# A change to a kernel

A Trainium2 kernel in raw Bass. Each change is traced through the code before it is run; then its result is given, and at the end why.

## The inputs

The reference program's inputs, by name, type and shape:

~~~text
x: float32 [10000, 128]
adj: float32 [10000, 10000]
L0_gnn_item_feat: float32 [10000, 128]
L0_gnn_W_item: float32 [128, 128]
L0_gnn_b_item: float32 [128]
L0_gnn_W_user: float32 [128, 128]
L0_gnn_b_user: float32 [128]
L0_ffn_Wg: float32 [128, 8]
L0_ffn_bg: float32 [8]
L0_ffn_bias: float32 [8]
L0_ffn_W1: float32 [8, 128, 256]
L0_ffn_b1: float32 [8, 256]
L0_ffn_W2: float32 [8, 256, 128]
L0_ffn_b2: float32 [8, 128]
~~~

## The kernel

This version passes the check below. Parts that the changes do not touch are left out, as marked.

~~~python
from contextlib import ExitStack
import concourse.bass as bass
from concourse import mybir
F32 = mybir.dt.float32
F32R = mybir.dt.float32r
U32 = mybir.dt.uint32
ALU = mybir.AluOpType
ACT = mybir.ActivationFunctionType
P = 128
N = 10000
D = 128
E = 8
H = 256
HC = E * H // P
BLOCK = 512
FULL = N // BLOCK
LAST = N - FULL * BLOCK
BLOCKS = FULL + 1
Q = 4
assert LAST > 0 and BLOCK == Q * P and LAST % (2 * Q) == 0
TILES = -(-N // P)
CHUNKS = [3] * 23 + [2] * 5
CH = len(CHUNKS)
FIRST = [sum(CHUNKS[:c]) for c in range(CH + 1)]
RING = 4
AHEAD_HI, AHEAD_LO = 3, 2
assert sum(CHUNKS) == TILES and CH % RING == 0
GROUPS = -(-TILES // 4)
HR = 4
ITEMS = HR - 1
H_AHEAD = 3
QUARTER = HC * P // 4
EPS = 1e-5
TURN_X1, TURN_LN, GATE, TURN_C, TURN_X, USER = 5, 13, 19, 28, 60, 70
LAYER1 = [30 + round(4.08 * k) for k in range(HC)]
LAYER2 = [s + 9 for s in LAYER1]
RESULT = LAYER2[-1] - TILES
W1_AT = 8
LOAD_X, LOAD_XT = 12, 23
assert LAYER1[-1] - TILES < TURN_LN and RESULT + 1 < LAYER2[0] and LAYER1[-1] < 2 * TILES
C_ID, C_WU, C_WG, C_B1, C_BU, C_IOTA, C_END = 0, 128, 256, 264, 280, 281, 313
S_WI, S_B2, S_BG, S_BIAS, S_END = 0, 128, 256, 288, 320
def chunk_of(slot):
    return next(c for c in range(CH) if slot < FIRST[c + 1])
def width(b):
    return LAST if isinstance(b, int) and b == BLOCKS - 1 else BLOCK
def build(nc, adjT, adjT_last, itemT, x, x_last, xT, xT_last, w1, w2, consts, item_bias, selectors, start,
          outT, outT_last):
    with ExitStack() as ctx:
        def sb(name, shape, dt=F32):
            return ctx.enter_context(nc.sbuf_tensor(name, shape, dt))
        def ps(name):
            return ctx.enter_context(nc.psum_tensor(name, [P, BLOCK], F32))
        def sem(name):
            return ctx.enter_context(nc.semaphore(name))
        raw = sb("raw", [P, RING, max(CHUNKS) * BLOCK])
        adj_hi = sb("adj_hi", [P, RING, max(CHUNKS) * BLOCK], F32R)
        adj_lo = sb("adj_lo", [P, RING, max(CHUNKS) * BLOCK], F32R)
        h_hi = sb("h_hi", [P, TILES, D], F32R)
        h_lo = sb("h_lo", [P, TILES, D], F32R)
        w1_hi = sb("w1_hi", [P, HC * P], F32R)
        w1_lo = sb("w1_lo", [P, HC * P], F32R)
        w2_sb = sb("w2_sb", [P, HC * P])
        cst = sb("cst", [P, C_END])
        gate_bias = sb("gate_bias", [P, Q, E])
        wg_hi = sb("wg_hi", [P, E], F32R)
        wg_lo = sb("wg_lo", [P, E], F32R)
        select = sb("select", [2 * E, E, P], F32R)
        b2_hi = sb("b2_hi", [2 * E, D], F32R)
        b2_lo = sb("b2_lo", [2 * E, D], F32R)
        rows = sb("rows", [P, Q, D])
        cols = sb("cols", [P, BLOCK])
        xT_sb = sb("xT_sb", [P, BLOCK])
        x1T = sb("x1T", [P, BLOCK])
        x1T_old = sb("x1T_old", [P, BLOCK])
        out_sb = sb("out_sb", [P, BLOCK])
        w1_raw = [x1T_old, out_sb, x1T, cols]
        ln_hi = sb("ln_hi", [P, BLOCK], F32R)
        ln_lo = sb("ln_lo", [P, BLOCK], F32R)
        pre = sb("pre", [P, 2, BLOCK])
# ... lines 81 to 93 left out
        egap = sb("egap", [P, Q])
        den = sb("den", [P, Q])
        wt = sb("wt", [P, 2, Q])
        hot = sb("hot", [P, 2, Q, E])
        comb = sb("comb", [P, Q, E])
        comb_hi = sb("comb_hi", [P, Q, E], F32R)
        comb_two = sb("comb_two", [P, Q, 2 * E])
        combT = sb("combT", [2 * E, BLOCK], F32R)
        ident = cst[:, C_ID:C_ID + P]
        wuT = cst[:, C_WU:C_WU + D]
        wg = cst[:, C_WG:C_WG + E]
        b1 = cst[:, C_B1:C_B1 + HC]
        b_user = cst[:, C_BU:C_BU + 1]
        iota = cst[:, C_IOTA:C_IOTA + Q * E].rearrange("p (q e) -> p q e", q=Q)
        wiT = xT_sb[:, S_WI:S_WI + D]
        b2_raw = xT_sb[0:2 * E, S_B2:S_B2 + D]
        bg = xT_sb[:, S_BG:S_BG + Q * E].rearrange("p (q e) -> p q e", q=Q)
        bias = xT_sb[:, S_BIAS:S_BIAS + Q * E].rearrange("p (q e) -> p q e", q=Q)
        item_bc = hid_sb[:, ITEMS, :]
        acc = ps("acc")
        y = ps("y")
        hid = [ps(f"hid{i}") for i in range(2)]
        wgt = [ps(f"wgt{i}") for i in range(2)]
        turn_a = ps("turn_a")
        turn_b = ps("turn_b")
        const_loaded = sem("const_loaded")
        item_loaded = [sem(f"item_loaded{i}") for i in range(ITEMS)]
        w1_loaded = sem("w1_loaded")
        w2_loaded = sem("w2_loaded")
        select_made = sem("select_made")
        small_made = sem("small_made")
        half_made = sem("half_made")
        h_made = sem("h_made")
        h_full = sem("h_full")
        h_hi_made = sem("h_hi_made")
        h_lo_made = sem("h_lo_made")
        w_hi_made = sem("w_hi_made")
        w_lo_made = sem("w_lo_made")
        raw_loaded = [sem(f"raw_loaded{i}") for i in range(RING)]
        hi_ready = sem("hi_ready")
        lo_ready = sem("lo_ready")
# ... lines 135 to 160 left out
        comb_turned = sem("comb_turned")
        combT_ready = sem("combT_ready")
# ... lines 163 to 170 left out
        ROUTER_STEPS = 11
        SMALL = 5
        CONSTS = 4
        def upto(b, age, per, i):
            return b * per + (i + 1 - age * per)
        block = ctx.enter_context(nc.Block())
        @block.sync
        def _(sp):
            def of(full, last, b):
                if isinstance(b, int) and b == BLOCKS - 1:
                    return last
                return full[bass.ds(b, 1)].rearrange("a p n -> (a p) n")
            def load_items(g):
                if g >= ITEMS:
                    sp.wait_ge(h_made, g - ITEMS + 1)
                n = min(4, TILES - 4 * g) * P
                sp.dma_start(hid_sb[:, g % ITEMS, 0:n], itemT[:, 4 * g * P:4 * g * P + n])\
                  .then_inc(item_loaded[g % ITEMS], 16)
            def load_adj(b, c):
                w = width(b)
                sp.dma_start(raw[:, c % RING, 0:CHUNKS[c] * w],
                             of(adjT, adjT_last, b)[:, FIRST[c] * w:FIRST[c + 1] * w])\
                  .then_inc(raw_loaded[c % RING], 16)
            def load_x(b):
                w = width(b)
                if not (isinstance(b, int) and b == 0):
                    sp.wait_ge(ln_turned, b)
                sp.dma_start(rows[0:w // Q, :, :].rearrange("p q d -> p (q d)"), of(x, x_last, b))\
                  .then_inc(x_loaded, 16)
            def load_xT(b):
                w = width(b)
                if isinstance(b, int) and b == 0:
                    sp.wait_ge(h_full, GROUPS)
                else:
                    sp.wait_ge(x1_ready, b)
                sp.dma_start(xT_sb[:, 0:w], of(xT, xT_last, b)).then_inc(xT_loaded, 16)
            def store(b, age):
                w = width(b - age)
                sp.wait_ge(out_ready, b - (age - 1))
                sp.dma_start(of(outT, outT_last, b - age), out_sb[:, 0:w]).then_inc(out_stored, 16)
            def iteration(b, adj, next_adj, old):
                for c in range(CH):
                    if c + RING < CH and adj:
                        sp.wait_ge(lo_ready, upto(b, 0, CH, c))
                        load_adj(b, c + RING)
                    elif c + RING >= CH and next_adj:
                        sp.wait_ge(lo_ready, upto(b, 0, CH, c))
                        load_adj(b + 1, c + RING - CH)
                    if adj and c == LOAD_X:
                        load_x(b)
                    if adj and c == LOAD_XT:
                        load_xT(b)
                    if old and c == chunk_of(RESULT) + 3:
                        store(b, 2)
                    if isinstance(b, int) and b == 0:
                        for g in range(ITEMS, GROUPS):
                            if c == chunk_of(max(4 * (g - ITEMS - H_AHEAD), 0)):
                                load_items(g)
            sp.dma_start(xT_sb[:, 0:S_END], start).then_inc(const_loaded, 16)
            sp.dma_start(cst[:, :], consts).then_inc(const_loaded, 16)
            load_items(0)
            sp.dma_start(item_bc, item_bias).then_inc(const_loaded, 16)
            sp.dma_start(pre[0:2 * E, :, :].rearrange("p a b -> p (a b)"), selectors).then_inc(const_loaded, 16)
            load_adj(0, 0)
            load_items(1)
            load_items(2)
            for c in range(1, RING):
                load_adj(0, c)
            for i in range(4):
                sp.dma_start(w1_raw[i][:, :], w1[:, i * QUARTER:(i + 1) * QUARTER]).then_inc(w1_loaded, 16)
            sp.dma_start(w2_sb[:, :], w2).then_inc(w2_loaded, 16)
            iteration(0, True, True, False)
            iteration(1, True, True, False)
            with sp.Fori(2, BLOCKS - 2) as b:
                iteration(b, True, True, True)
            iteration(BLOCKS - 2, True, True, True)
            iteration(BLOCKS - 1, True, False, True)
            store(BLOCKS, 2)
            store(BLOCKS + 1, 2)
            sp.wait_ge(out_stored, 16 * BLOCKS)
        @block.tensor
        def _(pe):
            def product(out, hi, lo, m_hi, m_lo, start, stop):
                pe.matmul(out, hi, m_hi, start=start, stop=False)
                pe.matmul(out, hi, m_lo, start=False, stop=False)
                return pe.matmul(out, lo, m_hi, start=False, stop=stop)
            def make_h(g):
                if g == 0:
                    pe.wait_ge(const_loaded, 16 * CONSTS)
                if g >= 2:
                    pe.wait_ge(h_full, g - 1)
                pe.wait_ge(item_loaded[g % ITEMS], 16 * (g // ITEMS + 1))
                for t in range(min(4, TILES - 4 * g)):
                    mm = pe.matmul(hid[g % 2][:, t * D:(t + 1) * D], hid_sb[:, g % ITEMS, t * P:(t + 1) * P], wiT,
                                   start=True, stop=True)
                mm.then_inc(h_made, 1)
            def turn(out, source, rows_in, done):
                for q in range(Q):
                    mm = pe.transpose(out(q), source(q), ident[0:rows_in, 0:rows_in])
                mm.then_inc(done, 1)
            def adj_tile(b, t):
                w = width(b)
                c = chunk_of(t)
                i = t - FIRST[c]
                if isinstance(b, int) and b == 0 and t % 4 == 0:
                    pe.wait_ge(h_hi_made, t // 4 + 1)
                    pe.wait_ge(h_lo_made, t // 4 + 1)
                if i == 0:
                    pe.wait_ge(hi_ready, upto(b, 0, CH, c))
                    pe.wait_ge(lo_ready, upto(b, 0, CH, c))
                at = slice(i * w, (i + 1) * w)
                mm = product(acc[:, 0:w], h_hi[:, t, :], h_lo[:, t, :],
                             adj_hi[:, c % RING, at], adj_lo[:, c % RING, at],
                             start=(t == 0), stop=(t == TILES - 1))
                if i == CHUNKS[c] - 1:
                    mm.then_inc(chunk_used, 1)
            def gate(b, age):
                u = width(b - age) // Q
                pe.wait_ge(ln_lo_made, upto(b, age, 1, 0))
                for q in range(Q):
                    mm = product(turn_a[0:u, q * E:(q + 1) * E], ln_hi[:, q * u:(q + 1) * u],
                                 ln_lo[:, q * u:(q + 1) * u], wg_hi[:, :], wg_lo[:, :], start=True, stop=True)
                mm.then_inc(gate_done, 1)
            def layer1(b, age, k):
                w = width(b - age)
                if k == 0:
                    pe.wait_ge(w_lo_made, 4)
                if k >= 2:
                    pe.wait_ge(pre_ready, upto(b, age, HC, k - 2))
                at = slice(k * P, (k + 1) * P)
                product(hid[k % 2][:, 0:w], w1_hi[:, at], w1_lo[:, at], ln_hi[:, 0:w], ln_lo[:, 0:w],
                        start=True, stop=True).then_inc(hid_done, 1)
            def spread_weights(b, age, e):
                w = width(b - age)
                if e == 0:
                    pe.wait_ge(combT_ready, upto(b, age, 1, 0))
                if e >= 2:
                    pe.wait_ge(hid_ready, upto(b, age, HC, 2 * e - 3))
                pe.matmul(wgt[e % 2][:, 0:w], select[:, e, :], combT[:, 0:w],
                          start=True, stop=True).then_inc(wgt_done, 1)
            def layer2(b, age, k):
                w = width(b - age)
                if k == 0:
                    if not (isinstance(b, int) and b == 1):
                        pe.wait_ge(out_ready, upto(b, 2, 1, 0))
                    pe.matmul(y[:, 0:w], b2_hi[:, :], combT[:, 0:w], start=True, stop=False)
                    pe.matmul(y[:, 0:w], b2_lo[:, :], combT[:, 0:w], start=False, stop=False)
                pe.wait_ge(hid_ready, upto(b, age, HC, k))
                pe.matmul(y[:, 0:w], w2_sb[:, k * P:(k + 1) * P], hid_sb[:, k % HR, 0:w],
                          start=False, stop=(k == HC - 1)).then_inc(hid_used, 1)
            def iteration(b, adj, prev, old):
                w = width(b)
                u = width(b - 1) // Q
                for s in range(TILES):
                    if isinstance(b, int) and b == 0 and s % 4 == 0 and s // 4 + H_AHEAD < GROUPS:
                        make_h(s // 4 + H_AHEAD)
                    if prev and s == TURN_X1:
                        pe.wait_ge(x1_ready, upto(b, 1, 1, 0))
                        turn(lambda q: turn_a[0:u, q * D:(q + 1) * D],
                             lambda q: x1T[:, q * u:(q + 1) * u], P, x1_turned)
                    if prev and s == TURN_LN:
                        pe.wait_ge(x1_normed, upto(b, 1, 1, 0))
                        turn(lambda q: turn_b[:, q * u:(q + 1) * u], lambda q: rows[0:u, q, :], u, ln_turned)
                    if prev and s == GATE:
                        gate(b, 1)
                    if prev and s == TURN_C:
                        pe.wait_ge(comb_ready, upto(b, 1, 1, 0))
                        turn(lambda q: turn_b[0:2 * E, q * u:(q + 1) * u],
                             lambda q: comb_two[0:u, q, :], u, comb_turned)
                    for age in (1, 2):
                        slot = s + (age - 1) * TILES
                        for k in range(HC):
                            if (prev, old)[age - 1] and slot == LAYER1[k]:
                                layer1(b, age, k)
                                if k % 2 == 0:
                                    spread_weights(b, age, k // 2)
                            if (prev, old)[age - 1] and slot == LAYER2[k]:
                                layer2(b, age, k)
                    if adj and s == TURN_X:
                        pe.wait_ge(x_normed, upto(b, 0, 1, 0))
                        turn(lambda q: turn_a[:, q * (w // Q):(q + 1) * (w // Q)],
                             lambda q: rows[0:w // Q, q, :], w // Q, x_turned)
                    if adj and s == USER:
                        pe.wait_ge(xcols_ready, upto(b, 0, 1, 0))
                        pe.matmul(acc[:, 0:w], wuT, cols[:, 0:w], start=False, stop=False)
                    if adj:
                        if s == 0 and prev:
                            pe.wait_ge(acc_read, upto(b, 1, 1, 0))
                        adj_tile(b, s)
                if adj:
                    pe.drain().then_inc(acc_done, 1)
            for g in range(H_AHEAD):
                make_h(g)
            iteration(0, True, False, False)
            pe.wait_ge(small_made, SMALL)
            pe.wait_ge(select_made, 1)
            pe.wait_ge(w2_loaded, 16)
            iteration(1, True, True, False)
            with pe.Fori(2, BLOCKS - 1) as b:
# ... lines 370 to 374 left out
        def _(act):
            def copy(out, in_):
                return act.activation(out, in_, ACT.Copy)
            def hi(b, c):
                act.wait_ge(raw_loaded[c % RING], b * (16 * CH // RING) + 16 * (c // RING + 1))
                if not (isinstance(b, int) and b == 0 and c < RING):
                    act.wait_ge(chunk_used, b * CH + (c - RING + 1))
                n = CHUNKS[c] * width(b)
                copy(adj_hi[:, c % RING, 0:n], raw[:, c % RING, 0:n]).then_inc(hi_ready, 1)
            def h_hi_part(g):
                n = min(4, TILES - 4 * g)
                act.wait_ge(h_full, g + 1)
                copy(h_hi[:, 4 * g:4 * g + n, :].rearrange("p t d -> p (t d)"),
                     pre[:, g % 2, 0:n * D]).then_inc(h_hi_made, 1)
            def normalise(source, i, u, done):
                for q in range(Q):
                    last = act.activation(rows[0:u, q, :], source(q), ACT.Identity,
                                          bias=shift[0:u, i, q:q + 1], scale=rstd[0:u, i, q:q + 1])
                last.then_inc(done, 1)
            def relu_hidden(b, age, k):
                w = width(b - age)
                act.wait_ge(hid_done, upto(b, age, HC, k))
                if k >= 2:
                    act.wait_ge(hid_ready, upto(b, age, HC, k - 2))
                act.activation(pre[:, k % 2, 0:w], hid[k % 2][:, 0:w], ACT.Relu,
                               bias=b1[:, k:k + 1]).then_inc(pre_ready, 1)
            def iteration(b, adj, next_adj, prev, old):
                w = width(b)
                wp = width(b - 1)
                for c in range(CH):
                    if adj and c + AHEAD_HI < CH:
                        hi(b, c + AHEAD_HI)
                    elif next_adj and c + AHEAD_HI >= CH:
                        hi(b + 1, c + AHEAD_HI - CH)
                    if isinstance(b, int) and b == 0:
                        for g in range(H_AHEAD, GROUPS):
                            if c == chunk_of(4 * (g - H_AHEAD)):
                                h_hi_part(g)
                        if W1_AT <= c < W1_AT + 4:
                            i = c - W1_AT
                            act.wait_ge(w1_loaded, 64)
                            copy(w1_hi[:, i * QUARTER:(i + 1) * QUARTER], w1_raw[i][:, :]).then_inc(w_hi_made, 1)
                    if prev and c == chunk_of(TURN_LN) - 1:
                        act.wait_ge(x1_shift, upto(b, 1, 1, 0))
                        normalise(lambda q: turn_a[0:wp // Q, q * D:(q + 1) * D], 0, wp // Q, x1_normed)
                    if prev and c == chunk_of(TURN_LN):
                        act.wait_ge(ln_turned, upto(b, 1, 1, 0))
                        copy(ln_hi[:, 0:wp], turn_b[:, 0:wp]).then_inc(ln_hi_made, 1)
                        copy(cols[:, 0:wp], turn_b[:, 0:wp]).then_inc(ln_cols, 1)
                    if prev and c == chunk_of(GATE) + 2:
                        act.wait_ge(gap_ready, upto(b, 1, 1, 0))
                        act.activation(egap[:, :], gap[:, :], ACT.Exp).then_inc(egap_ready, 1)
                    if prev and c == chunk_of(TURN_C):
                        act.wait_ge(comb_turned, upto(b, 1, 1, 0))
                        copy(combT[:, 0:wp], turn_b[0:2 * E, 0:wp]).then_inc(combT_ready, 1)
                    for age in (1, 2):
                        for k in range(HC):
                            slot = LAYER1[k] - (age - 1) * TILES
                            if (prev, old)[age - 1] and 0 <= slot < TILES and chunk_of(slot) == c:
                                relu_hidden(b, age, k)
                    if adj and c == chunk_of(TURN_X) - 2:
                        act.wait_ge(x_shift, upto(b, 0, 1, 0))
                        normalise(lambda q: rows[0:w // Q, q, :], 1, w // Q, x_normed)
                    if adj and c == chunk_of(TURN_X):
                        act.wait_ge(x_turned, upto(b, 0, 1, 0))
                        copy(cols[:, 0:w], turn_a[:, 0:w]).then_inc(xcols_ready, 1)
                if adj:
                    act.wait_ge(acc_done, upto(b, 0, 1, 0))
                    act.activation(cols[:, 0:w], acc[:, 0:w], ACT.Relu, bias=b_user).then_inc(acc_read, 1)
            act.wait_ge(const_loaded, 16 * CONSTS)
            copy(select[:, :, :].rearrange("p e m -> p (e m)"),
                 pre[0:2 * E, :, :].rearrange("p a b -> p (a b)")).then_inc(select_made, 1)
            copy(b2_hi[:, :], b2_raw).then_inc(small_made, 1)
            copy(wg_hi[:, :], wg).then_inc(small_made, 1)
            hi(0, 0)
            for g in range(H_AHEAD):
                h_hi_part(g)
            for c in range(1, AHEAD_HI):
                hi(0, c)
# ... lines 454 to 462 left out
        def _(pool):
            def root(i, steps, count, rooted):
                pool.wait_ge(steps, count)
                pool.tensor_tensor(rstd[:, i, :], var_eps[:, i, :], minus_half[:, :], ALU.pow).then_inc(rooted, 1)
            pool.memset(minus_half[:, :], -0.5).then_inc(half_made, 1)
            pool.wait_ge(half_made, 1)
            root(1, x_stats, 3, x_rstd)
            with pool.Fori(1, BLOCKS) as b:
                root(0, x1_stats, upto(b, 1, 3, 2), x1_rstd)
                root(1, x_stats, upto(b, 0, 3, 2), x_rstd)
            root(0, x1_stats, 3 * BLOCKS, x1_rstd)
        @block.vector
        def _(dve):
            def lo(b, c):
                dve.wait_ge(hi_ready, upto(b, 0, CH, c))
                n = CHUNKS[c] * width(b)
                dve.tensor_tensor(adj_lo[:, c % RING, 0:n], raw[:, c % RING, 0:n],
                                  adj_hi[:, c % RING, 0:n], ALU.subtract).then_inc(lo_ready, 1)
            def h_with_bias(g):
                n = min(4, TILES - 4 * g) * D
                dve.wait_ge(h_made, g + 1)
                if g == 0:
                    dve.wait_ge(select_made, 1)
                if g >= 2:
                    dve.wait_ge(h_lo_made, g - 1)
                dve.tensor_tensor(pre[:, g % 2, 0:n], hid[g % 2][:, 0:n], item_bc[:, 0:n], ALU.add)\
                   .then_inc(h_full, 1)
            def h_lo_part(g):
                n = min(4, TILES - 4 * g)
                dve.wait_ge(h_hi_made, g + 1)
                dve.tensor_tensor(h_lo[:, 4 * g:4 * g + n, :].rearrange("p t d -> p (t d)"),
                                  pre[:, g % 2, 0:n * D],
                                  h_hi[:, 4 * g:4 * g + n, :].rearrange("p t d -> p (t d)"),
                                  ALU.subtract).then_inc(h_lo_made, 1)
            def carry_wait():
                dve.memset(spacer[:, :], 0.0)
            def moments_of(source, i, u, b, age, steps):
                for q in range(Q):
                    last = dve.bn_stats(stats[0:u, i, q, :], source(q))
                last.then_inc(steps, 1)
                dve.wait_ge(steps, upto(b, age, 3, 0))
                carry_wait()
                for q in range(Q):
                    last = dve.bn_aggr(moments[0:u, i, q, :], stats[0:u, i, q, :])
                last.then_inc(steps, 1)
                dve.wait_ge(steps, upto(b, age, 3, 1))
                dve.tensor_scalar(var_eps[0:u, i, :], moments[0:u, i, :, 1], EPS, None, ALU.add).then_inc(steps, 1)
            def shift_of(i, u, b, age, rooted, done):
                dve.wait_ge(rooted, upto(b, age, 1, 0))
                dve.scalar_tensor_tensor(out=shift[0:u, i, :], in0=moments[0:u, i, :, 0], scalar=-1.0,
                                         in1=rstd[0:u, i, :], op0=ALU.mult, op1=ALU.mult).then_inc(done, 1)
            def wide(v):
                return v.broadcast_to([P, Q, E])
            def router_steps(b, age, step):
                def then(instruction):
                    nonlocal step
                    step += 1
                    instruction.then_inc(router, 1)
                    dve.wait_ge(router, upto(b, age, ROUTER_STEPS, step - 1))
                return then
            def route_top(b, age):
# ... lines 524 to 531 left out
                then(last)
                dve.tensor_tensor(gap[:, :], top[:, :, 1], top[:, :, 0], ALU.subtract).then_inc(gap_ready, 1)
                for q in range(Q):
                    last = dve.max_index(top_at[:, q, :], top[:, q, :], logits[:, q, :])
                then(last)
                then(dve.tensor_copy(top_f[:, :, :], top_at[:, :, 0:2]))
                for j in range(2):
                    last = dve.tensor_tensor(hot[:, j, :, :], iota, wide(top_f[:, :, j:j + 1]), ALU.is_equal)
                last.then_inc(router, 1)
            def route_weights(b, age):
                then = router_steps(b, age, 5)
# ... lines 543 to 545 left out
                then(dve.tensor_tensor(wt[:, 1, :], egap[:, :], wt[:, 0, :], ALU.mult))
                for j in range(2):
                    last = dve.tensor_tensor(hot[:, j, :, :], hot[:, j, :, :],
                                             wide(wt[:, j, :].unsqueeze(2)), ALU.mult)
                then(last)
                then(dve.tensor_tensor(comb[:, :, :], hot[:, 0, :, :], hot[:, 1, :, :], ALU.add))
                then(dve.tensor_copy(comb_hi[:, :, :], comb[:, :, :]))
                dve.tensor_copy(comb_two[:, :, 0:E], comb_hi[:, :, :].bitcast(F32))
                dve.tensor_tensor(comb_two[:, :, E:2 * E], comb[:, :, :], comb_hi[:, :, :].bitcast(F32),
                                  ALU.subtract).then_inc(comb_ready, 1)
            def weigh(b, age, k):
                w = width(b - age)
                dve.wait_ge(pre_ready, upto(b, age, HC, k))
                if k % 2 == 0:
                    dve.wait_ge(wgt_done, upto(b, age, E, k // 2))
                if k >= HR:
                    dve.wait_ge(hid_used, upto(b, age, HC, k - HR))
                dve.tensor_tensor(hid_sb[:, k % HR, 0:w], pre[:, k % 2, 0:w], wgt[k // 2 % 2][:, 0:w],
                                  ALU.mult).then_inc(hid_ready, 1)
            def result(b, age):
                w = width(b - age)
                dve.wait_ge(hid_used, upto(b, age, HC, HC - 1))
                dve.wait_ge(old_ready, upto(b, age, 1, 0))
                if not (isinstance(b, int) and b == age):
                    dve.wait_ge(out_stored, upto(b, age + 1, 16, 15))
                dve.tensor_tensor(out_sb[:, 0:w], y[:, 0:w], x1T_old[:, 0:w], ALU.add).then_inc(out_ready, 1)
            def keep_x1(b, age):
                w = width(b - age)
                if not (isinstance(b, int) and b == age):
                    dve.wait_ge(out_ready, upto(b, age + 1, 1, 0))
                dve.wait_ge(x1_ready, upto(b, age, 1, 0))
                dve.tensor_copy(x1T_old[:, 0:w], x1T[:, 0:w]).then_inc(old_ready, 1)
            def iteration(b, adj, next_adj, prev, old):
                w = width(b)
                u = width(b - 1) // Q
                for c in range(CH):
                    if adj and c + AHEAD_LO < CH:
                        lo(b, c + AHEAD_LO)
                    elif next_adj and c + AHEAD_LO >= CH:
                        lo(b + 1, c + AHEAD_LO - CH)
                    if isinstance(b, int) and b == 0:
                        for g in range(H_AHEAD, GROUPS):
                            if c == chunk_of(4 * (g - H_AHEAD)):
                                h_with_bias(g)
                                h_lo_part(g)
                        if W1_AT <= c < W1_AT + 4:
                            at = slice((c - W1_AT) * QUARTER, (c - W1_AT + 1) * QUARTER)
                            dve.wait_ge(w_hi_made, c - W1_AT + 1)
                            dve.tensor_tensor(w1_lo[:, at], w1_raw[c - W1_AT][:, :], w1_hi[:, at],
                                              ALU.subtract).then_inc(w_lo_made, 1)
                    if prev and c == chunk_of(TURN_X1):
                        dve.wait_ge(x1_turned, upto(b, 1, 1, 0))
                        moments_of(lambda q: turn_a[0:u, q * D:(q + 1) * D], 0, u, b, 1, x1_stats)
                    if prev and c == chunk_of(TURN_X1) + 1:
                        shift_of(0, u, b, 1, x1_rstd, x1_shift)
                    if prev and c == chunk_of(TURN_LN) + 1:
                        dve.wait_ge(ln_cols, upto(b, 1, 1, 0))
                        dve.tensor_tensor(ln_lo[:, 0:Q * u], cols[:, 0:Q * u], ln_hi[:, 0:Q * u], ALU.subtract)\
                           .then_inc(ln_lo_made, 1)
                    if prev and c == chunk_of(GATE) + 1:
                        route_top(b, 1)
                    if prev and c == chunk_of(GATE) + 2:
                        route_weights(b, 1)
                    for age in (1, 2):
                        for k in range(HC):
                            slot = LAYER1[k] - (age - 1) * TILES
                            if (prev, old)[age - 1] and 0 <= slot < TILES and chunk_of(slot) == c:
                                weigh(b, age, k)
                    if old and c == chunk_of(RESULT) + 1:
                        result(b, 2)
                    if prev and c == chunk_of(RESULT) + 2:
                        keep_x1(b, 1)
                    if adj and c == chunk_of(TURN_X) - 4:
                        dve.wait_ge(x_loaded, upto(b, 0, 16, 15))
                        moments_of(lambda q: rows[0:w // Q, q, :], 1, w // Q, b, 0, x_stats)
                    if adj and c == chunk_of(TURN_X) - 3:
                        shift_of(1, w // Q, b, 0, x_rstd, x_shift)
                if adj:
                    dve.wait_ge(acc_read, upto(b, 0, 1, 0))
                    if prev:
                        dve.wait_ge(old_ready, upto(b, 1, 1, 0))
                    dve.wait_ge(xT_loaded, upto(b, 0, 16, 15))
                    dve.tensor_tensor(x1T[:, 0:w], cols[:, 0:w], xT_sb[:, 0:w], ALU.add).then_inc(x1_ready, 1)
            dve.memset(var_eps[:, :, :], 1.0)
            dve.memset(logits[:, :, :], 0.0)
            dve.wait_ge(const_loaded, 16 * CONSTS)
            dve.tensor_tensor(gate_bias[:, :, :], bg, bias, ALU.add).then_inc(small_made, 1)
            for g in range(H_AHEAD):
                h_with_bias(g)
                if g == 0:
                    lo(0, 0)
                h_lo_part(g)
            dve.wait_ge(small_made, 3)
            dve.tensor_tensor(b2_lo[:, :], b2_raw, b2_hi[:, :], ALU.subtract).then_inc(small_made, 1)
            dve.tensor_tensor(wg_lo[:, :], wg, wg_hi[:, :], ALU.subtract).then_inc(small_made, 1)
            for c in range(1, AHEAD_LO):
                lo(0, c)
            iteration(0, True, True, False, False)
            iteration(1, True, True, True, False)
            iteration(2, True, True, True, True)
# ... lines 646 to 651 left out
def kernel(**inputs):
    import numpy as np
    import concourse.bacc as bacc
    from concourse.bass_utils import run_bass_kernel_spmd as run
    a = {k: np.asarray(v) for k, v in inputs.items()}
    x, adj = a["x"], a["adj"]
    f32 = np.float32
    pad = TILES * P - N
    def by_block(v, layout):
        full = [layout(v[b * BLOCK:(b + 1) * BLOCK]) for b in range(FULL)]
        return np.stack(full), layout(v[FULL * BLOCK:])
    def adj_layout(v):
        t = np.zeros((TILES * P, len(v)), f32)
        t[:N] = v.T
        return t.reshape(TILES, P, len(v)).transpose(1, 0, 2).reshape(P, TILES * len(v))
    adj_t, adj_t_last = by_block(adj, adj_layout)
    x_rows, x_rows_last = by_block(x, lambda v: v.reshape(Q, -1, D).transpose(1, 0, 2).reshape(-1, Q * D))
    x_t, x_t_last = by_block(x, lambda v: v.T)
    item_t = np.pad(a["L0_gnn_item_feat"], ((0, pad), (0, 0))).T
    consts = np.zeros((P, C_END), f32)
    consts[:, C_ID:C_ID + P] = np.eye(P, dtype=f32)
    consts[:, C_WU:C_WU + D] = a["L0_gnn_W_user"].T
    consts[:, C_WG:C_WG + E] = a["L0_ffn_Wg"]
    consts[:, C_B1:C_B1 + HC] = a["L0_ffn_b1"].reshape(HC, P).T
    consts[:, C_BU] = a["L0_gnn_b_user"]
    consts[:, C_IOTA:C_IOTA + Q * E] = np.tile(np.arange(E, dtype=f32), Q)
    start = np.zeros((P, S_END), f32)
    start[:, S_WI:S_WI + D] = a["L0_gnn_W_item"].T
    start[0:2 * E, S_B2:S_B2 + D] = np.concatenate([a["L0_ffn_b2"], a["L0_ffn_b2"]], axis=0)
    start[:, S_BG:S_BG + Q * E] = np.tile(a["L0_ffn_bg"], Q)
    start[:, S_BIAS:S_BIAS + Q * E] = np.tile(a["L0_ffn_bias"], Q)
    selectors = np.zeros((2, E, E, P), f32)
    for e in range(E):
        selectors[:, e, e, :] = 1.0
    arrays = {
        "adjT": adj_t,
        "adjT_last": adj_t_last,
        "itemT": item_t,
        "x": x_rows,
        "x_last": x_rows_last,
        "xT": x_t,
        "xT_last": x_t_last,
        "w1": a["L0_ffn_W1"].transpose(1, 0, 2).reshape(D, E * H),
        "w2": a["L0_ffn_W2"].reshape(HC, P, D).transpose(1, 0, 2).reshape(P, HC * D),
        "consts": consts,
        "item_bias": np.tile(a["L0_gnn_b_item"], (P, 4)),
        "selectors": selectors.reshape(2 * E, E * P),
        "start": start,
    }
    nc = bacc.Bacc("TRN2", target_bir_lowering=False, num_devices=1, dynamic_dma_scratch_size=1024)
    feed, args = {}, []
    for name, array in arrays.items():
        feed[name + "_dram"] = np.ascontiguousarray(array)
        args.append(nc.dram_tensor(name + "_dram", array.shape, F32, kind="ExternalInput").ap())
    for name, shape in (("outT_dram", (FULL, D, BLOCK)), ("outT_last_dram", (D, LAST))):
        args.append(nc.dram_tensor(name, shape, F32, kind="ExternalOutput").ap())
# ... lines 708 to 713 left out
~~~

## The check

Each version is built for the chip and then run in the instruction-level simulator with its race detector on. The run must end, and the outputs must be finite and agree with the reference within bounds. A version can fail by a data race, a semaphore race, a deadlock, NaN or inf, wrong values, a read of memory that it has not written, or a refusal by the build. The simulator fills memory that was never written with NaN and refuses most reads of bytes that still belong to an earlier tile.

## Change 1, to the kernel above

~~~diff
--- before.py
+++ after.py
@@ -31,15 +31,19 @@
 H_AHEAD = 3
 QUARTER = HC * P // 4
 EPS = 1e-5
+TAIL = N - (TILES - 1) * P
+QUAD = 32
+assert 0 < TAIL <= QUAD and P == 4 * QUAD
+CR = 4 * E
 TURN_X1, TURN_LN, GATE, TURN_C, TURN_X, USER = 5, 13, 19, 28, 60, 70
 LAYER1 = [30 + round(4.08 * k) for k in range(HC)]
 LAYER2 = [s + 9 for s in LAYER1]
 RESULT = LAYER2[-1] - TILES
-W1_AT = 8
+W1_AT = 12
 LOAD_X, LOAD_XT = 12, 23
 assert LAYER1[-1] - TILES < TURN_LN and RESULT + 1 < LAYER2[0] and LAYER1[-1] < 2 * TILES
 C_ID, C_WU, C_WG, C_B1, C_BU, C_IOTA, C_END = 0, 128, 256, 264, 280, 281, 313
-S_WI, S_B2, S_BG, S_BIAS, S_END = 0, 128, 256, 288, 320
+S_WI, S_B2, S_B2_LOW, S_SIGN, S_BG, S_BIAS, S_END = 0, 128, 256, 384, 385, 417, 449
 def chunk_of(slot):
     return next(c for c in range(CH) if slot < FIRST[c + 1])
 def width(b):
@@ -65,9 +69,8 @@
         gate_bias = sb("gate_bias", [P, Q, E])
         wg_hi = sb("wg_hi", [P, E], F32R)
         wg_lo = sb("wg_lo", [P, E], F32R)
-        select = sb("select", [2 * E, E, P], F32R)
-        b2_hi = sb("b2_hi", [2 * E, D], F32R)
-        b2_lo = sb("b2_lo", [2 * E, D], F32R)
+        select = sb("select", [CR, E, P], F32R)
+        b2_both = sb("b2_both", [CR, D], F32R)
         rows = sb("rows", [P, Q, D])
         cols = sb("cols", [P, BLOCK])
         xT_sb = sb("xT_sb", [P, BLOCK])
@@ -97,8 +100,8 @@
         hot = sb("hot", [P, 2, Q, E])
         comb = sb("comb", [P, Q, E])
         comb_hi = sb("comb_hi", [P, Q, E], F32R)
-        comb_two = sb("comb_two", [P, Q, 2 * E])
-        combT = sb("combT", [2 * E, BLOCK], F32R)
+        comb_two = sb("comb_two", [P, Q, 2, 2 * E])
+        combT = sb("combT", [CR, BLOCK], F32R)
         ident = cst[:, C_ID:C_ID + P]
         wuT = cst[:, C_WU:C_WU + D]
         wg = cst[:, C_WG:C_WG + E]
@@ -106,7 +109,9 @@
         b_user = cst[:, C_BU:C_BU + 1]
         iota = cst[:, C_IOTA:C_IOTA + Q * E].rearrange("p (q e) -> p q e", q=Q)
         wiT = xT_sb[:, S_WI:S_WI + D]
-        b2_raw = xT_sb[0:2 * E, S_B2:S_B2 + D]
+        b2_raw = xT_sb[0:CR, S_B2:S_B2 + D]
+        b2_low = xT_sb[0:CR, S_B2_LOW:S_B2_LOW + D]
+        b2_sign = xT_sb[0:CR, S_SIGN:S_SIGN + 1]
         bg = xT_sb[:, S_BG:S_BG + Q * E].rearrange("p (q e) -> p q e", q=Q)
         bias = xT_sb[:, S_BIAS:S_BIAS + Q * E].rearrange("p (q e) -> p q e", q=Q)
         item_bc = hid_sb[:, ITEMS, :]
@@ -223,22 +228,26 @@
                     if old and c == chunk_of(RESULT) + 3:
                         store(b, 2)
                     if isinstance(b, int) and b == 0:
-                        for g in range(ITEMS, GROUPS):
-                            if c == chunk_of(max(4 * (g - ITEMS - H_AHEAD), 0)):
+                        for g in range(ITEMS + H_AHEAD, GROUPS):
+                            if c == chunk_of(4 * (g - ITEMS - H_AHEAD)):
                                 load_items(g)
+                        if 4 <= c < 8:
+                            i = c - 4
+                            sp.dma_start(w1_raw[i][:, :], w1[:, i * QUARTER:(i + 1) * QUARTER]).then_inc(w1_loaded, 16)
+                        if c == 10:
+                            sp.dma_start(w2_sb[:, :], w2).then_inc(w2_loaded, 16)
             sp.dma_start(xT_sb[:, 0:S_END], start).then_inc(const_loaded, 16)
             sp.dma_start(cst[:, :], consts).then_inc(const_loaded, 16)
             load_items(0)
             sp.dma_start(item_bc, item_bias).then_inc(const_loaded, 16)
-            sp.dma_start(pre[0:2 * E, :, :].rearrange("p a b -> p (a b)"), selectors).then_inc(const_loaded, 16)
+            sp.dma_start(pre[0:CR, :, :].rearrange("p a b -> p (a b)"), selectors).then_inc(const_loaded, 16)
             load_adj(0, 0)
             load_items(1)
             load_items(2)
             for c in range(1, RING):
                 load_adj(0, c)
-            for i in range(4):
-                sp.dma_start(w1_raw[i][:, :], w1[:, i * QUARTER:(i + 1) * QUARTER]).then_inc(w1_loaded, 16)
-            sp.dma_start(w2_sb[:, :], w2).then_inc(w2_loaded, 16)
+            for g in range(ITEMS, ITEMS + H_AHEAD):
+                load_items(g)
             iteration(0, True, True, False)
             iteration(1, True, True, False)
             with sp.Fori(2, BLOCKS - 2) as b:
@@ -279,9 +288,11 @@
                     pe.wait_ge(hi_ready, upto(b, 0, CH, c))
                     pe.wait_ge(lo_ready, upto(b, 0, CH, c))
                 at = slice(i * w, (i + 1) * w)
-                mm = product(acc[:, 0:w], h_hi[:, t, :], h_lo[:, t, :],
-                             adj_hi[:, c % RING, at], adj_lo[:, c % RING, at],
-                             start=(t == 0), stop=(t == TILES - 1))
+                if t < TILES - 1:
+                    mm = product(acc[:, 0:w], h_hi[:, t, :], h_lo[:, t, :],
+                                 adj_hi[:, c % RING, at], adj_lo[:, c % RING, at], start=(t == 0), stop=False)
+                else:
+                    mm = pe.matmul(acc[:, 0:w], h_hi[:, t, :], adj_hi[:, c % RING, at], start=False, stop=True)
                 if i == CHUNKS[c] - 1:
                     mm.then_inc(chunk_used, 1)
             def gate(b, age):
@@ -313,8 +324,7 @@
                 if k == 0:
                     if not (isinstance(b, int) and b == 1):
                         pe.wait_ge(out_ready, upto(b, 2, 1, 0))
-                    pe.matmul(y[:, 0:w], b2_hi[:, :], combT[:, 0:w], start=True, stop=False)
-                    pe.matmul(y[:, 0:w], b2_lo[:, :], combT[:, 0:w], start=False, stop=False)
+                    pe.matmul(y[:, 0:w], b2_both[:, :], combT[:, 0:w], start=True, stop=False)
                 pe.wait_ge(hid_ready, upto(b, age, HC, k))
                 pe.matmul(y[:, 0:w], w2_sb[:, k * P:(k + 1) * P], hid_sb[:, k % HR, 0:w],
                           start=False, stop=(k == HC - 1)).then_inc(hid_used, 1)
@@ -335,8 +345,8 @@
                         gate(b, 1)
                     if prev and s == TURN_C:
                         pe.wait_ge(comb_ready, upto(b, 1, 1, 0))
-                        turn(lambda q: turn_b[0:2 * E, q * u:(q + 1) * u],
-                             lambda q: comb_two[0:u, q, :], u, comb_turned)
+                        turn(lambda q: turn_b[0:CR, q * u:(q + 1) * u],
+                             lambda q: comb_two[0:u, q, :, :].rearrange("p r e -> p (r e)"), u, comb_turned)
                     for age in (1, 2):
                         slot = s + (age - 1) * TILES
                         for k in range(HC):
@@ -402,14 +412,15 @@
                 w = width(b)
                 wp = width(b - 1)
                 for c in range(CH):
+                    if isinstance(b, int) and b == 0:
+                        for g in range(H_AHEAD, GROUPS):
+                            if c == chunk_of(4 * (g - H_AHEAD)):
+                                h_hi_part(g)
                     if adj and c + AHEAD_HI < CH:
                         hi(b, c + AHEAD_HI)
                     elif next_adj and c + AHEAD_HI >= CH:
                         hi(b + 1, c + AHEAD_HI - CH)
                     if isinstance(b, int) and b == 0:
-                        for g in range(H_AHEAD, GROUPS):
-                            if c == chunk_of(4 * (g - H_AHEAD)):
-                                h_hi_part(g)
                         if W1_AT <= c < W1_AT + 4:
                             i = c - W1_AT
                             act.wait_ge(w1_loaded, 64)
@@ -426,7 +437,7 @@
                         act.activation(egap[:, :], gap[:, :], ACT.Exp).then_inc(egap_ready, 1)
                     if prev and c == chunk_of(TURN_C):
                         act.wait_ge(comb_turned, upto(b, 1, 1, 0))
-                        copy(combT[:, 0:wp], turn_b[0:2 * E, 0:wp]).then_inc(combT_ready, 1)
+                        copy(combT[:, 0:wp], turn_b[0:CR, 0:wp]).then_inc(combT_ready, 1)
                     for age in (1, 2):
                         for k in range(HC):
                             slot = LAYER1[k] - (age - 1) * TILES
@@ -443,8 +454,8 @@
                     act.activation(cols[:, 0:w], acc[:, 0:w], ACT.Relu, bias=b_user).then_inc(acc_read, 1)
             act.wait_ge(const_loaded, 16 * CONSTS)
             copy(select[:, :, :].rearrange("p e m -> p (e m)"),
-                 pre[0:2 * E, :, :].rearrange("p a b -> p (a b)")).then_inc(select_made, 1)
-            copy(b2_hi[:, :], b2_raw).then_inc(small_made, 1)
+                 pre[0:CR, :, :].rearrange("p a b -> p (a b)")).then_inc(select_made, 1)
+            copy(b2_both[:, :], b2_raw).then_inc(small_made, 1)
             copy(wg_hi[:, :], wg).then_inc(small_made, 1)
             hi(0, 0)
             for g in range(H_AHEAD):
@@ -475,9 +486,15 @@
         def _(dve):
             def lo(b, c):
                 dve.wait_ge(hi_ready, upto(b, 0, CH, c))
-                n = CHUNKS[c] * width(b)
-                dve.tensor_tensor(adj_lo[:, c % RING, 0:n], raw[:, c % RING, 0:n],
-                                  adj_hi[:, c % RING, 0:n], ALU.subtract).then_inc(lo_ready, 1)
+                w = width(b)
+                n = (CHUNKS[c] - (c == CH - 1)) * w
+                last = dve.tensor_tensor(adj_lo[:, c % RING, 0:n], raw[:, c % RING, 0:n],
+                                         adj_hi[:, c % RING, 0:n], ALU.subtract)
+                if c == CH - 1:
+                    low = slice(2 * QUAD, P)
+                    last = dve.tensor_tensor(adj_hi[low, c % RING, n:n + w], raw[low, c % RING, n:n + w],
+                                             adj_hi[low, c % RING, n:n + w], ALU.subtract)
+                last.then_inc(lo_ready, 1)
             def h_with_bias(g):
                 n = min(4, TILES - 4 * g) * D
                 dve.wait_ge(h_made, g + 1)
@@ -488,12 +505,17 @@
                 dve.tensor_tensor(pre[:, g % 2, 0:n], hid[g % 2][:, 0:n], item_bc[:, 0:n], ALU.add)\
                    .then_inc(h_full, 1)
             def h_lo_part(g):
-                n = min(4, TILES - 4 * g)
+                n = min(4, TILES - 1 - 4 * g)
                 dve.wait_ge(h_hi_made, g + 1)
-                dve.tensor_tensor(h_lo[:, 4 * g:4 * g + n, :].rearrange("p t d -> p (t d)"),
-                                  pre[:, g % 2, 0:n * D],
-                                  h_hi[:, 4 * g:4 * g + n, :].rearrange("p t d -> p (t d)"),
-                                  ALU.subtract).then_inc(h_lo_made, 1)
+                last = dve.tensor_tensor(h_lo[:, 4 * g:4 * g + n, :].rearrange("p t d -> p (t d)"),
+                                         pre[:, g % 2, 0:n * D],
+                                         h_hi[:, 4 * g:4 * g + n, :].rearrange("p t d -> p (t d)"),
+                                         ALU.subtract)
+                if g == GROUPS - 1:
+                    for low in (slice(QUAD, 2 * QUAD), slice(3 * QUAD, P)):
+                        last = dve.tensor_tensor(h_hi[low, TILES - 1, :], pre[low, g % 2, n * D:(n + 1) * D],
+                                                 h_hi[low, TILES - 1, :], ALU.subtract)
+                last.then_inc(h_lo_made, 1)
             def carry_wait():
                 dve.memset(spacer[:, :], 0.0)
             def moments_of(source, i, u, b, age, steps):
@@ -513,6 +535,8 @@
                                          in1=rstd[0:u, i, :], op0=ALU.mult, op1=ALU.mult).then_inc(done, 1)
             def wide(v):
                 return v.broadcast_to([P, Q, E])
+            def twice(v):
+                return v.unsqueeze(2).broadcast_to([P, Q, 2, E])
             def router_steps(b, age, step):
                 def then(instruction):
                     nonlocal step
@@ -550,8 +574,9 @@
                 then(last)
                 then(dve.tensor_tensor(comb[:, :, :], hot[:, 0, :, :], hot[:, 1, :, :], ALU.add))
                 then(dve.tensor_copy(comb_hi[:, :, :], comb[:, :, :]))
-                dve.tensor_copy(comb_two[:, :, 0:E], comb_hi[:, :, :].bitcast(F32))
-                dve.tensor_tensor(comb_two[:, :, E:2 * E], comb[:, :, :], comb_hi[:, :, :].bitcast(F32),
+                hi = twice(comb_hi[:, :, :].bitcast(F32))
+                dve.tensor_copy(comb_two[:, :, :, 0:E], hi)
+                dve.tensor_tensor(comb_two[:, :, :, E:2 * E], twice(comb[:, :, :]), hi,
                                   ALU.subtract).then_inc(comb_ready, 1)
             def weigh(b, age, k):
                 w = width(b - age)
@@ -579,15 +604,17 @@
                 w = width(b)
                 u = width(b - 1) // Q
                 for c in range(CH):
+                    makes_h = [g for g in range(H_AHEAD, GROUPS) if c == chunk_of(4 * (g - H_AHEAD))]
+                    if isinstance(b, int) and b == 0:
+                        for g in makes_h:
+                            h_with_bias(g)
                     if adj and c + AHEAD_LO < CH:
                         lo(b, c + AHEAD_LO)
                     elif next_adj and c + AHEAD_LO >= CH:
                         lo(b + 1, c + AHEAD_LO - CH)
                     if isinstance(b, int) and b == 0:
-                        for g in range(H_AHEAD, GROUPS):
-                            if c == chunk_of(4 * (g - H_AHEAD)):
-                                h_with_bias(g)
-                                h_lo_part(g)
+                        for g in makes_h:
+                            h_lo_part(g)
                         if W1_AT <= c < W1_AT + 4:
                             at = slice((c - W1_AT) * QUARTER, (c - W1_AT + 1) * QUARTER)
                             dve.wait_ge(w_hi_made, c - W1_AT + 1)
@@ -636,7 +663,8 @@
                     lo(0, 0)
                 h_lo_part(g)
             dve.wait_ge(small_made, 3)
-            dve.tensor_tensor(b2_lo[:, :], b2_raw, b2_hi[:, :], ALU.subtract).then_inc(small_made, 1)
+            dve.scalar_tensor_tensor(out=b2_both[:, :], in0=b2_both[:, :], scalar=b2_sign, in1=b2_low,
+                                     op0=ALU.mult, op1=ALU.add).then_inc(small_made, 1)
             dve.tensor_tensor(wg_lo[:, :], wg, wg_hi[:, :], ALU.subtract).then_inc(small_made, 1)
             for c in range(1, AHEAD_LO):
                 lo(0, c)
@@ -656,18 +684,22 @@
     a = {k: np.asarray(v) for k, v in inputs.items()}
     x, adj = a["x"], a["adj"]
     f32 = np.float32
-    pad = TILES * P - N
     def by_block(v, layout):
         full = [layout(v[b * BLOCK:(b + 1) * BLOCK]) for b in range(FULL)]
         return np.stack(full), layout(v[FULL * BLOCK:])
+    def items_padded(v):
+        t = np.zeros((TILES * P, v.shape[1]), f32)
+        t[:N - TAIL] = v[:N - TAIL]
+        for row in range(N - TAIL, TILES * P, QUAD):
+            t[row:row + TAIL] = v[N - TAIL:]
+        return t
     def adj_layout(v):
-        t = np.zeros((TILES * P, len(v)), f32)
-        t[:N] = v.T
+        t = items_padded(v.T)
         return t.reshape(TILES, P, len(v)).transpose(1, 0, 2).reshape(P, TILES * len(v))
     adj_t, adj_t_last = by_block(adj, adj_layout)
     x_rows, x_rows_last = by_block(x, lambda v: v.reshape(Q, -1, D).transpose(1, 0, 2).reshape(-1, Q * D))
     x_t, x_t_last = by_block(x, lambda v: v.T)
-    item_t = np.pad(a["L0_gnn_item_feat"], ((0, pad), (0, 0))).T
+    item_t = items_padded(a["L0_gnn_item_feat"]).T
     consts = np.zeros((P, C_END), f32)
     consts[:, C_ID:C_ID + P] = np.eye(P, dtype=f32)
     consts[:, C_WU:C_WU + D] = a["L0_gnn_W_user"].T
@@ -677,12 +709,16 @@
     consts[:, C_IOTA:C_IOTA + Q * E] = np.tile(np.arange(E, dtype=f32), Q)
     start = np.zeros((P, S_END), f32)
     start[:, S_WI:S_WI + D] = a["L0_gnn_W_item"].T
-    start[0:2 * E, S_B2:S_B2 + D] = np.concatenate([a["L0_ffn_b2"], a["L0_ffn_b2"]], axis=0)
+    for row in range(0, CR, E):
+        start[row:row + E, S_B2:S_B2 + D] = a["L0_ffn_b2"]
+        if row >= 2 * E:
+            start[row:row + E, S_B2_LOW:S_B2_LOW + D] = a["L0_ffn_b2"]
+    start[0:CR, S_SIGN] = [1.0] * (2 * E) + [-1.0] * (2 * E)
     start[:, S_BG:S_BG + Q * E] = np.tile(a["L0_ffn_bg"], Q)
     start[:, S_BIAS:S_BIAS + Q * E] = np.tile(a["L0_ffn_bias"], Q)
-    selectors = np.zeros((2, E, E, P), f32)
+    selectors = np.zeros((CR, E, P), f32)
     for e in range(E):
-        selectors[:, e, e, :] = 1.0
+        selectors[[e, E + e], e, :] = 1.0
     arrays = {
         "adjT": adj_t,
         "adjT_last": adj_t_last,
@@ -695,7 +731,7 @@
         "w2": a["L0_ffn_W2"].reshape(HC, P, D).transpose(1, 0, 2).reshape(P, HC * D),
         "consts": consts,
         "item_bias": np.tile(a["L0_gnn_b_item"], (P, 4)),
-        "selectors": selectors.reshape(2 * E, E * P),
+        "selectors": selectors.reshape(CR, E * P),
         "start": start,
     }
     nc = bacc.Bacc("TRN2", target_bir_lowering=False, num_devices=1, dynamic_dma_scratch_size=1024)
~~~

### Trace

1. Hunks in order.
 - Constants: `TAIL`, `QUAD`, `CR`, `W1_AT` 8→12, and new column offsets in `xT_sb`.
 - Tensors: `select` becomes 32 rows, `b2_both` replaces `b2_hi`/`b2_lo`, and `comb_two` and `combT` widen. Views `b2_low` and `b2_sign` are new.
 - sync: items 3..5 load before iteration 0, W1 at c=4..7, W2 at c=10.
 - tensor: the last tile takes one matmul, `y` takes one bias matmul, and the combination turn yields 32 rows.
 - scalar: `h_hi_part` moves ahead of `hi`; the copies are resized.
 - vector: `lo` and `h_lo_part` gain in-place subtracts, `twice` is added, `h_with_bias` moves ahead of `lo`, and `b2_both` gets a `scalar_tensor_tensor`.
 - host: tail rows are repeated, and `start` and `selectors` are rebuilt.

2. Constants. TILES=79, so TAIL = 10000-78*128 = 16 and the assert holds. `items_padded` writes the 16 tail rows at 9984, 10016, 10048 and 10080, which are partitions 0, 32, 64 and 96 of tile 78. The other 64 rows are zero. There h equals the item bias, but adj is 0 in both hi and lo form, so they add nothing.

3. Does one matmul for tile 78 equal the three-term product? `h_lo_part(19)` overwrites `h_hi[low, 78]` on partitions 32..63 and 96..127 with pre-hi. `lo` at c=27 overwrites `adj_hi[low]` on 64..127 with raw-hi. By quadrant the terms are hh·ah, hl·ah, hh·al, hl·al. That is the full product, with the small lo·lo term added. Chunk 27 has CHUNKS=2 and holds tiles 77 and 78, so `n = (2-1)*w`. Thus n:n+w is tile 78: columns 512..1023, or 272..543 in the last block. `load_adj` fills 2*w columns, so raw is written there.

4. h bounds. At g=19, `n = min(4, 79-1-76)` = 2, so `h_lo` covers tiles 76 and 77, and `pre[low, 1, 256:384]` is tile 78. `h_with_bias(19)` writes 3*128 = 384 columns, which covers that. At g=18, min(4,6)=4. `h_lo[:,78]` and the tail of `adj_lo` are never written. Is either read? The else branch reads only `h_hi[:, t, :]` and `adj_hi`, so neither is.

5. Ordering of the in-place writes. The subtract in `lo` runs after `hi_ready`. PE waits `hi_ready` and `lo_ready` for chunk 27 before tile 77, and `lo_ready` now rides on the second instruction. Does that also vouch for the first? The Trainium skill's PSUM page calls the VectorE queue strict FIFO, and the printed `moments_of` uses the same last-of-a-run increment; the two write disjoint bytes. The next `hi` into that slot waits `chunk_used`, which follows PE's wait on `lo_ready`. SP reloads raw only after `lo_ready`, behind both reads. For h, PE at t=76 waits `h_hi_made` 20 and `h_lo_made` 20, and the latter is posted after the third subtract. Before that PE touches only tiles up to 75. Ordered.

6. Operand legality. Starts are partitions 32, 64 and 96, and both SBUF inputs share a quadrant, so the hang condition on the Trainium skill's VectorE page is not met. Output exactly overlays in1, element for element, in a two-input op. Outputs are F32R, the type the matmul reads.

7. Bias path. `start` spans 449 of 512 columns; offsets 256, 384, 385 and 417 do not overlap. ACT copies `b2_raw` (32 rows) to `b2_both`, rounded. DVE waits `small_made` 3 (b2 copy, wg copy, gate_bias) and forms sign*hi + low. Rows 0..15 stay hi; rows 16..31 become b2-hi. Counts then reach 4 and 5 = SMALL. `load_xT(0)` overwrites these columns only after `h_full` 20, which DVE posts later than this instruction, so `b2_sign` and `b2_low` are safe.

8. Combination rows. `comb_two[p,q,r,:]` holds hi in 0..7 and lo in 8..15 for r=0 and 1, so combT rows are hi, lo, hi, lo. Against b2 rows hi, hi, lo, lo, all four terms appear. Selectors are 1 on rows e and E+e and zero on 16..31, so expert weight = hi+lo once. The copy from `pre[0:CR]` has 1024 columns on both sides, and `h_with_bias(0)` waits `select_made`.

9. Is `twice` legal? [P,Q,E].unsqueeze(2) gives [P,Q,1,E], as `wt[...].unsqueeze(2)` inserts at index 2. The broadcast has steps 8, 0, 1: three free dims. The Trainium skill gives `tensor_tensor` three 3-D patterns, and its SBUF page keeps the partition count outside the step/count pairs. It fits. The output's Q step 32 = 2*16 even merges. The rearrange for the turn gives [u,32], contiguous; output 32 partitions by u=128 or 68. Part of `route_weights` is left out, but the `comb` lines are printed.

10. Could moving `h_with_bias` before `lo` deadlock? At c=0: PE runs make_h(3) at s=0, needing `h_full` 2 and item 3. DVE then does h_with_bias(3), ACT h_hi_part(3) and hi(3), DVE lo(2) on hi(2), already made. Middle, c=12, g=12, s=36: PE must pass tile 35 in chunk 11, needing lo(11), made at DVE c=9, and hi(11), made at ACT c=8. Last, g=19, s=64, chunk 21: tile 63 lies in chunk 21, whose lo came at c=19 and hi at c=18. Each chunk holds at most one such g, since chunks have ≤3 slots and groups are 4 apart. Hence `h_lo_made` ≥ g-1 was already posted by earlier trips. No cycle.

11. SP prologue: items 3, 4, 5 wait `h_made` 1, 2, 3. Does make_h(0..2) need anything SP issues later? It needs constants, items 0..2 and `h_full` 1, all already issued or derived. Inside, g=6 at c=0 waits `h_made` 4, which make_h(3) supplies with item 3 loaded. At g=19, slot 52, it waits make_h(16) at s=52, same slot. Fine.

12. W1 moved: DMAs at c=4..7, ACT waits 64 at c=12 for all four, DVE follows on `w_hi_made`. SP reaches c=7 on `lo_ready` 8, well before. Is `cols` (quarter 3) overwritten early? DVE reads it at c=15; ACT writes cols at c=20, after waiting (at c=18) for `x_shift`, which DVE posts at c=17. `x1T`, `x1T_old` and `out_sb` are next written by DVE behind its `acc_read` wait, which covers its own reads through ACT's `x_shift` wait, and after `w_hi_made`. PE waits `w2_loaded` before iteration 1. Closed.

13. SBUF: b2 loses 512 bytes, `comb_two` gains 256; net shrinkage.

14. Weighing: no fault emerged. The riskiest access is the in-place rewrite of `adj_hi[low]`, closed by PE's `pe.wait_ge(lo_ready, upto(b, 0, CH, c))` and `last.then_inc(lo_ready, 1)`. A residual doubt is the builder's handling of the broadcast pattern. The forecast is that the check will be met.

Verdict before the run: it passes the check (chance of passing: 88 in 100).

### Result

The version passed the check.

## Why change 1 passed

A near version failed with a data race:

~~~text
RaceCondition: Single-core race (core 0)
WRITE(h_hi) without proper synchronization with prior op READ(h_hi) which is DVE instruction #85, but this WRITE is only synchronized with DVE instructions through #83.
Prior Instruction I-3755 : DVE TensorTensor wait:S[h_hi_made]>=20 out=[dt.float32r@h_lo_set+9728:[[10112, 128], [1, 384]]] in=[dt.float32@pre_set+512:[[1024, 128], [1, 384]], dt.float32r@h_hi_set+9728:[[10112, 128], [1, 384]]] op=AluOpType.subtract 
Current Instruction I-3756 : DVE TensorTensor out=[dt.float32r@h_hi_set+333568:[[10112, 32], [1, 128]]] in=[dt.float32@pre_set+33536:[[1024, 32], [1, 128]], dt.float32r@h_hi_set+333568:[[10112, 32], [1, 128]]] op=AluOpType.subtract 
~~~

From that version to this one (the hunks that bear on the fault; 9 others are left out):

~~~diff
--- before.py
+++ after.py
@@ -506,5 +506,5 @@
                    .then_inc(h_full, 1)
             def h_lo_part(g):
-                n = min(4, TILES - 4 * g)
+                n = min(4, TILES - 1 - 4 * g)
                 dve.wait_ge(h_hi_made, g + 1)
                 last = dve.tensor_tensor(h_lo[:, 4 * g:4 * g + n, :].rearrange("p t d -> p (t d)"),
@@ -513,5 +513,4 @@
                                          ALU.subtract)
                 if g == GROUPS - 1:
-                    n -= 1
                     for low in (slice(QUAD, 2 * QUAD), slice(3 * QUAD, P)):
                         last = dve.tensor_tensor(h_hi[low, TILES - 1, :], pre[low, g % 2, n * D:(n + 1) * D],
~~~

The place that could most easily have broken is in `h_lo_part` at g = 19, where `h_hi` of the last tile is rewritten in place right after another DVE subtract, with no wait between them.

`n = min(4, TILES - 1 - 4 * g)` gives 2 there. The first subtract reads `h_hi` columns 9728 to 9983 (tiles 76 and 77). The two in-place subtracts touch only columns 9984 to 10111 (tile 78), on partitions 32..63 and 96..127. Nothing overlaps, so nothing needs ordering.

The near version had `n = min(4, TILES - 4 * g)`, which is 3, and lowered it by `n -= 1` only after the first subtract. Its message shows this: I-3755 reads `h_hi_set+9728` over 384 columns, tiles 76 to 78. I-3756 writes `h_hi_set+333568`, which is 32·10112 + 9984: tile 78 from partition 32. I-3756 was synchronised only through #83, and the read is #85.

The rule comes from the message: a write over bytes that the previous DVE instruction reads needs a wait or an explicit drain even on one engine.

`lo` at c = 27 keeps apart likewise: `(CHUNKS[c] - (c == CH - 1)) * w` stops the first subtract at column w, where the in-place one begins.

On a chip. No chip run of this version is shown, and a pass in the simulator leaves that open.

The trace in hindsight. Steps 3 and 4 hold the deciding numbers: n = w in `lo`, and 2 tiles in `h_lo_part`. Step 5 argued from disjoint writes and the place of the increments. It did not ask whether the first subtract reads what the next one overwrites in `h_hi`, so the real risk was closed by its numbers but not named; step 14 named `adj_hi` instead.

Step 4 is false in "the tail of `adj_lo` are never written": chunk 27 uses slot 3, where chunk 3 writes columns 0..1535 and chunk 23 writes 0..1023. The bytes are stale, and still unread.

Step 9 judged that the broadcast pattern fits, and step 14 left the builder's handling of it open; the pass settles that for this build. `route_weights` is partly left out.

To carry over. When a change adds an in-place rewrite right after another instruction on the same VectorE queue, compare the rewritten range with what the earlier instruction reads, as well as writes, and find a wait, an explicit drain or disjoint ranges.
